# A change to a kernel

A Trainium2 kernel in raw Bass. Each change is traced through the code before it is run; then its result is given, and at the end why.

## The inputs

The reference program's inputs, by name, type and shape:

~~~text
x: float32 [8, 256, 256]
cond_64: float32 [8, 64]
fside_16xSxS_0: float32 [16, 256, 256]
mask_BxS_bk0: bool [8, 256]
L0_cond_wt: float32 [8, 256]
L0_cond_wg: float32 [8, 64]
L0_cond_w_gate: float32 [8, 256, 128]
L0_cond_w_up: float32 [8, 256, 128]
L0_cond_w_down: float32 [8, 128, 256]
L0_cond_sw_gate: float32 [256, 256]
L0_cond_sw_up: float32 [256, 256]
L0_cond_sw_down: float32 [256, 256]
L0_ffn_Wg: float32 [256, 8]
L0_ffn_bg: float32 [8]
L0_ffn_W1: float32 [8, 256, 512]
L0_ffn_b1: float32 [8, 512]
L0_ffn_W2: float32 [8, 512, 256]
L0_ffn_b2: float32 [8, 256]
L1_cond_g_in: float32 [256]
L1_cond_null_attn_bias: float32 [16]
L1_cond_Wq: float32 [256, 1024]
L1_cond_Wkv: float32 [256, 128]
L1_cond_Wo: float32 [1024, 256]
L1_cond_g_out: float32 [256]
L1_ffn_gate_w: float32 [16, 256]
L1_ffn_expert_bias: float32 [16]
L1_ffn_w1: float32 [16, 128, 256]
L1_ffn_b1: float32 [16, 128]
L1_ffn_w2: float32 [16, 256, 128]
L1_ffn_b2: float32 [16, 256]
L1_ffn_w3: float32 [16, 128, 256]
L1_ffn_b3: float32 [16, 128]
L1_ffn_sw1: float32 [256, 256]
L1_ffn_sb1: float32 [256]
L1_ffn_sw2: float32 [256, 256]
L1_ffn_sb2: float32 [256]
L1_ffn_sw3: float32 [256, 256]
L1_ffn_sb3: float32 [256]
~~~

## The kernel

This version passes the check below. Parts that the changes do not touch are left out, as marked.

~~~python
from contextlib import ExitStack
import concourse.bass as bass
from concourse import mybir
F32 = mybir.dt.float32
F16 = mybir.dt.float16
I32 = mybir.dt.int32
U32 = mybir.dt.uint32
U8 = mybir.dt.uint8
ALU = mybir.AluOpType
ACT = mybir.ActivationFunctionType
AX_X = mybir.AxisListType.X
P = 128
BATCH, SEQ, DIM = 8, 256, 256
TOKENS = BATCH * SEQ
TT = TOKENS // P
KD = DIM // P
PAIRS = 2 * TOKENS
RING = 4
ROWS = 8
PAIR = 2
DEEP = 3
ROWS_DEEP = 2 * PAIR * DEEP
HEADS, DH = 16, 64
QT = SEQ // P
# ... lines 25 to 33 left out
NPAIR = HEADS // 2
QUAD = 4
CHUNKS = 2
UNITS = CHUNKS * TT // QUAD
# ... lines 38 to 46 stand in the diff
    return not isinstance(s0, int) or 0 <= s0 + off < n
def wait(eng, sem, value):
    if not isinstance(value, int) or value > 0:
        eng.wait_ge(sem, value)
def steps(eng, n, body, lead, lag, first=RING, by=RING):
# ... lines 52 to 63 left out
    def __init__(self, sem, name, depth=RING, part_of=None):
# ... lines 65 to 73 left out
        self.before = list(ring.count)
# ... lines 75 to 77 left out
        self.after = list(ring.count)
class Stage:
    def __init__(self, sem, name, experts, src, loads, eps):
        self.name, self.E, self.NT, self.src, self.loads, self.eps = name, experts, slot_tiles(experts), src, loads, eps
        self.weights_loaded = sem(f"{name}_weights_loaded")
        self.zeroed = sem(f"{name}_zeroed") if name == "d" else None
        self.tok_turned = sem(f"{name}_tok_turned")
        self.tokT_ready = sem(f"{name}_tokT_ready")
# ... lines 86 to 101 left out
        self.combined = sem(f"{name}_combined")
        self.combine_step = sem(f"{name}_combine_step")
class Ffn:
    def __init__(self, sem, name, n, hw, hk, kind, st, w_in, w_out, b_in, b_out):
        self.name, self.n, self.hw, self.hk, self.kind, self.st = name, n, hw, hk, kind, st
        self.w_in, self.w_out, self.b_in, self.b_out = w_in, w_out, b_in, b_out
        self.turned = sem(f"{name}_turned")
        self.xT_ready = sem(f"{name}_xT_ready")
        self.h_mm = sem(f"{name}_h_mm")
        self.h_pre = sem(f"{name}_h_pre")
        self.h_gate = sem(f"{name}_h_gate") if kind == "leaky" else None
        self.h_ready = sem(f"{name}_h_ready")
# ... lines 114 to 116 left out
        self.y_out = sem(f"{name}_y_out")
class Shared:
    def __init__(self, sem, name, kept, per_quad, x_of, hT, parts, w_in, w_out, b_in):
        self.x_of, self.hT, self.parts, self.w_in, self.w_out, self.b_in = x_of, hT, parts, w_in, w_out, b_in
        self.kept, self.per_quad = kept, per_quad
        self.h_mm = sem(f"{name}_h_mm")
        self.part_ready = sem(f"{name}_part_ready")
        self.h_leaky = sem(f"{name}_h_leaky") if b_in is None else None
        self.h_ready = sem(f"{name}_h_ready")
        self.y_mm = sem(f"{name}_y_mm")
        self.y_out = sem(f"{name}_y_out")
# ... lines 128 to 134 stand in the diff
        self.row_f, self.ends = self.small[:, 160:192], self.small[:, 112:128]
        self.both = region[:, 3 * 256:5 * 256].rearrange("p (c n) -> p c n", c=2)
class Attention:
    def __init__(self, sem, loads):
        self.loads = loads
# ... lines 140 to 159 left out
        self.qr_ready = sem("c_qr_ready")
# ... lines 161 to 163 left out
        self.score_ready = sem("c_score_ready")
# ... lines 165 to 176 left out
def build(nc, io):
    ctx = ExitStack()
    with ctx:
        def sb(name, shape, dt=F32):
            return ctx.enter_context(nc.sbuf_tensor(name, shape, dt))
        def sem(name):
            return ctx.enter_context(nc.semaphore(name))
        def carve(region, sizes):
            at, parts = 0, []
            for n in sizes:
                parts.append(region[:, at:at + n])
                at += n
            return parts
        x2 = sb("x2", [P, TT, DIM])
        acc = sb("acc", [P, TT, DIM])
        region_ac = sb("region_ac", [P, 10784])
        region_bd = sb("region_bd", [P, 22535])
        work = sb("work", [P, 8752])
        a_gu, a_down, a_sgu, a_sdown = carve(region_ac, [4096, 2048, 1024, 512])
        a_gu = a_gu.rearrange("p (e k n) -> p e k n", e=8, k=KD)
        a_down = a_down.rearrange("p (e n) -> p e n", e=8)
        a_sgu = a_sgu.rearrange("p (k n) -> p k n", k=KD)
        a_sdown = a_sdown.rearrange("p (k n) -> p k n", k=2)
        a_xT = x2[:, :, :].rearrange("p t n -> p (t n)")
        a_wr = region_bd[:, 0:DEEP * PAIR * 2 * KD * P].rearrange("p (r n) -> p r n", r=DEEP * PAIR)
        a_hT = region_bd[:, 20480:20480 + 2 * CHUNKS * QUAD * P]
        a_parts = region_bd[:, 14400:14400 + KEPT * 2 * QUAD * P]
# ... lines 204 to 213 left out
        d_w13, d_w2, d_s13, d_s2, d_b13, d_b2, d_sb13, c_kT, _, d_wr = carve(
# ... lines 215 to 218 left out
        d_s13 = d_s13.rearrange("p (k n) -> p k n", k=KD)
        d_s2 = d_s2.rearrange("p (k n) -> p k n", k=2)
# ... lines 221 to 225 left out
        t_raw, t_key, t_tmp, t_oh, t_top, t_den, t_pos, t_dest, t_cmp, t_cnt, t_val, t_row = carve(
            d_tmp, [32, 32, 64, 64, 4, 4, 32, 8, 256, 64, 64, 64])
        t_dest = t_dest.bitcast(U32).rearrange("p (r n) -> p r n", r=2)
# ... lines 229 to 235 stand in the diff
        xr = rows[:, ROWS:ROWS + RING, :]
        sum_rows = rows[:, 0:2 * SUMMED, :].rearrange("p (t c) n -> p t c n", c=2)
        xrT = inner[:, 0:512]
        b_xT, b_hT = carve(inner, [512, 2048])
        xT, hT = carve(inner, [DEEP * PAIR * DIM, RING * PAIR * P])
        logitsT = hT.rearrange("p (r n) -> p r n", r=2)
        xT = xT.rearrange("p (r i k n) -> p r i k n", r=DEEP, i=PAIR, k=KD)
        hT = hT.rearrange("p (r i n) -> p r i n", r=RING, i=PAIR)
# ... lines 244 to 323 left out
        psX = ctx.enter_context(nc.psum_tensor("psX", [P, 512], F32))
        psH = ctx.enter_context(nc.psum_tensor("psH", [P, 2, 512], F32))
        psHT = ctx.enter_context(nc.psum_tensor("psHT", [P, 2, 512], F32))
        psS = (psH, psHT)
        route_raw, route_key, route_tmp = (psH[:, 0, a:a + 32] for a in (400, 432, 464))
        psY = ctx.enter_context(nc.psum_tensor("psY", [P, 512], F32))
        psL = ctx.enter_context(nc.psum_tensor("psL", [P, 512], F32))
        psM = ctx.enter_context(nc.psum_tensor("psM", [P, 512], F32))
        router_x = [b[:, 0:DIM].rearrange("p (k n) -> p k n", k=KD) for b in (psX, psY)]
        pair_x = [b.rearrange("p (i k n) -> p i k n", i=PAIR, k=KD) for b in (psX[:, :], psL[:, :], psHT[:, 0, :])]
        pair_h = [b.rearrange("p (i j n) -> p i j n", i=PAIR, j=2) for b in (psH[:, 0, :], psH[:, 1, :], psHT[:, 1, :])]
        pair_y = [b.rearrange("p (i n) -> p i n", i=PAIR) for b in (psY[:, :], psM[:, :])]
        ffn_x = [b[:, 0:DIM].rearrange("p (k n) -> p k n", k=KD) for b in (psX, psL)]
# ... lines 337 to 343 stand in the diff
        values_x = psX[:, SEQ:SEQ + QT * DH].rearrange("p (i n) -> p i n", i=QT)
        y0_dram = nc.dram_tensor("y0_scratch", [TOKENS, DIM], F32, kind="Internal").ap()
        d_in = nc.dram_tensor("d_rows", [16 * TOKENS, ZROW], F32, kind="Internal").ap()
# ... lines 347 to 359 left out
        def wait_dma(eng, use, s0, off):
            eng.wait_ge(use.sems[off % len(use.sems)], done_dmas(use, s0, off))
# ... lines 362 to 376 left out
        def stage(name, experts, src, loads, eps):
            s = Stage(sem, name, experts, src, 16 * loads, eps)
            s.pair_dram = nc.dram_tensor(f"{name}_pairs", [PAIRS + s.NT * P, DIM], F32, kind="Internal").ap() if name != "a" else None
# ... lines 380 to 392 left out
        A = stage("a", 8, io["x"], 4, 1e-20)
        B = stage("b", 8, y0_dram, 3, 1e-9)
        D = stage("d", 16, None, 13, 1e-10)
        fA = ffn("af", A.NT, 256, 1, "leaky", st=A,
                 w_in=lambda j, k, t: a_wr[:, t % (DEEP * PAIR), k * 2 * P + j * P:k * 2 * P + (j + 1) * P],
                 w_out=lambda j, e: one(a_down, e), b_in=None, b_out=None)
        fB = ffn("bf", B.NT, 512, 4, "gelu", st=B,
                 w_in=lambda j, k, r: b_w1[:, r, (k * 4 + j) * P:(k * 4 + j + 1) * P],
                 w_out=lambda j, e: b_w2[:, bass.ds(e, 1), j, :].rearrange("p o n -> p (o n)"),
                 b_in=lambda e: one(b_b1, e).unsqueeze(2).to_broadcast([P, 4, P]), b_out=lambda e: one(b_b2, e))
# ... lines 403 to 412 stand in the diff
        def d_x_of(k, q):
# ... lines 414 to 422 stand in the diff
        fA.tiles, fD.tiles = (lambda f: lambda p: range(PAIR * p, min(PAIR * p + PAIR, f.n)))(fA), (lambda f: lambda p: range(PAIR * p, min(PAIR * p + PAIR, f.n)))(fD)
        fA.w_ring, fA.w_of = a_wr, lambda e: a_gu[:, bass.ds(e, 1), :, :].rearrange("p o k n -> p (o k n)")
        fD.w_ring, fD.w_of = d_wr, lambda e: d_w13[:, bass.ds(e, 1), :, :].rearrange("p o k n -> p (o k n)")
        fB.w1 = Use(w1_loaded, fB.n)
        rows_loaded = RingOf((w1_loaded, 0, RING), (slots_stored, 0, RING))
        fD.loaded = Use(rows_loaded, fD.n)
        D.slots_stored = Use(rows_gathered, fD.n)
        D.gathered = Use(RingOf((rows_loaded, RING, ROWS)), TT - SUMMED)
        D.summed = Use(RingOf((rows_loaded, 0, SUMMED)), SUMMED)
# ... lines 432 to 526 left out
        def pe_shared_in(pe, sh, i):
            q, c = i // CHUNKS, i % CHUNKS
            pe.wait_ge(sh.kept, sh.per_quad * (q + 1))
            if 2 <= i < KEPT + 2:
                pe.wait_ge(sh.part_ready, sh.parts_after(i - 2))
            elif i >= KEPT + 2:
                pe.wait_ge(sh.h_ready, i - 1)
            for n, bank in enumerate((psH, psHT)):
                at = (n * CHUNKS + c) * P
                for k in range(KD):
                    last = pe.matmul(bank[:, c, :], sh.w_in[:, k, at:at + P], sh.x_of(k, q),
                                     start=(k == 0), stop=(k == KD - 1))
            last.then_inc(sh.h_mm, 1)
        def pe_shared_out(pe, sh, q):
            pe.wait_ge(sh.h_ready, CHUNKS * (q + 1))
            for i in range(QUAD):
                t = QUAD * q + i
                wait(pe, sh.y_out, t - 1)
# ... lines 545 to 548 left out
        def pe_route_and_shared(pe, st):
# ... lines 550 to 552 left out
            pe_shared_in(pe, sh, 1)
            pe_expert_row(pe, st)
# ... lines 555 to 585 stand in the diff
                for t in range(first, last):
# ... lines 587 to 589 left out
            def out(q):
                wait(pe, B.tokT_ready, turned_before[q])
# ... lines 592 to 608 left out
        def act_shared_keep(act, sh, i):
# ... lines 610 to 639 stand in the diff
                    last = nc.scalar.activation(gate_diagonal(own, c), ident[:, :], ACT.Identity, scale=gates[:, c, t:t + 1])
            last.then_inc(sh.part_ready, 1)
        def act_shared_rest_a(act, sh):
            def turned(first, last):
                for t in range(first, last):
                    act.wait_ge(B.tok_turned, t + 1)
                    wait(act, B.logits_done, t - 1)
                    nc.scalar.copy(xrT[:, t % 2, :, :], router_x[t % 2]).then_inc(B.tokT_ready, 1)
# ... lines 648 to 654 left out
        def dve_shared_kept(dve, sh, i):
# ... lines 656 to 683 stand in the diff
                wait(pe, f.xT_ready, p - DEEP + 1)
# ... lines 685 to 689 left out
            def products_in(p):
                pe.wait_ge(f.xT_ready, p + 1)
                wait(pe, f.h_ready, p - DEEP + 1)
# ... lines 693 to 869 left out
        def dve_ffn_pairs(dve, f):
# ... lines 871 to 909 left out
            def homes(p):
                for t in f.tiles(p):
                    dve.wait_ge(*rows_landed(f, 0, t))
                n, t, at = len(f.tiles(p)), PAIR * p, PAIR * p % ROWS
# ... lines 914 to 919 left out
            for p in range(f.outs + 2):
# ... lines 921 to 924 left out
                if p >= 2:
# ... lines 926 to 932 stand in the diff
            dve.wait_ge(st.route_step, st.steps)
        def dve_best_of(dve, st, first, oh, key, top, den):
            v, m, E = nc.vector, HALF, st.E
            part = slice(first, first + m)
# ... lines 937 to 948 left out
        def dve_first_choice(dve, st, first):
            v, E = nc.vector, st.E
            part = slice(first, first + HALF)
# ... lines 952 to 1179 left out
        C = Attention(sem, 16 * 5)
        first_pair = Use(tokens_stored, 1)
        C.blocks_stored = Use(RingOf((tokens_stored, 0, 2)), NPAIR * BATCH)
        C.blocks_loaded = Use(RingOf((tokens_stored, 2, 4)), NPAIR * BATCH)
# ... lines 1184 to 1219 left out
        def pe_out(pe, p, j, b):
            pe.wait_ge(C.o_ready, p + 1)
            if j == 0:
                wait(pe, C.out_raw, 2 * b)
            for i in range(QT):
                last = pe.matmul(psM[:, i * DIM:(i + 1) * DIM], c_oT[:, p % 3, i * P:(i + 1) * P], c_wo[:, j, :],
                                 start=(j == 0 and i == 0), stop=(j == NPAIR - 1), skip_group_check=True)
            last.then_inc(C.wo_mm, 1)
# ... lines 1228 to 1247 left out
        def pe_z_turn(pe, b):
            if b == BATCH - 1:
                pe.wait_ge(D.psx_read, 2 * b - 1)
            elif b == BATCH - 2:
                pe.wait_ge(D.tokT_ready, b)
            else:
                pe.wait_ge(C.v_ready, b + 3)
            pe.wait_ge(D.token_ready, 4 * b + 2)
            for i in range(QT):
                for k in range(KD):
                    last = pe.transpose(rows_x[:, k, i, :], d_stage[:, b % 2, 0, i, k * P:(k + 1) * P], ident[:, :])
            last.then_inc(D.tok_turned, 1)
        def pe_z_logits(pe, b, bank):
            pe.wait_ge(D.tokT_ready, b + 1)
            zT = acc[:, QT * b:QT * b + QT, :].rearrange("p i n -> p (i n)").rearrange("p (k i n) -> p k i n", k=KD, i=QT)
            for i in range(QT):
                for k in range(KD):
                    last = pe.matmul(bank[:, 16 * i:16 * i + 16], zT[:, k, i, :], d_gw[:, k, :], start=(k == 0), stop=(k == KD - 1))
# ... lines 1266 to 1274 stand in the diff
            hot = d_hot[:, b % 2, :]
            earlier, own = hot[:, 0:16], [hot[:, 16 + 32 * c:48 + 32 * c] for c in range(2)]
            pe.matmul(bank[:, 0:32], before16[:, :], own[0], start=True, stop=False, skip_group_check=True)
            pe.matmul(bank[:, 0:32], before16[:, :], own[1], start=False, stop=False, skip_group_check=True)
            for c in range(2):
                pe.matmul(bank[:, 16:32], ones16[:, :], own[c][:, 0:16], start=False, stop=False, skip_group_check=True)
            last = pe.matmul(bank[:, 0:32].rearrange("p (i e) -> p i e", i=QT), ones16[:, :],
                             earlier.unsqueeze(1).to_broadcast([P, QT, 16]), start=False, stop=True, skip_group_check=True)
            if b == BATCH - 1:
                pe.matmul(bank[:, 32:48], ones16[:, :], earlier, start=False, stop=False, skip_group_check=True)
                for c in range(2):
                    for i in range(QT):
                        last = pe.matmul(bank[:, 32:48], ones16[:, :], own[c][:, 16 * i:16 * i + 16], start=False, stop=(c + i == 2),
                                         skip_group_check=True)
            last.then_inc(D.prefix_done, 1)
        def pe_z_tables(pe):
            pe.wait_ge(D.dest_ready, BATCH + 1)
            for j in range(4):
                last = pe.matmul(psL[:, 48 * j:48 * j + 48], t_den[:, j:j + 1].to_broadcast([P, P]), ident[:, 0:48],
# ... lines 1294 to 1310 stand in the diff
                s = p - LAG
                if not (last and j == NPAIR - 1):
# ... lines 1313 to 1330 stand in the diff
                    pe_v_turn(pe, b + 1)
# ... lines 1332 to 1337 stand in the diff
                    pe_out(pe, s - 1, (s - 1) % NPAIR, (s - 1) // NPAIR)
# ... lines 1339 to 1341 left out
        def pe_attention(pe):
# ... lines 1343 to 1351 left out
            batches(pe, pe_batch)
# ... lines 1353 to 1361 stand in the diff
            wait(act, C.kv_mm, b - 1)
            for k in range(KD):
                nc.scalar.activation(c_xnT[:, odd, k, :], rows_x[:, k, :, :].rearrange("p i n -> p (i n)"), ACT.Identity,
                                     scale=g_in[:, k:k + 1]).then_inc(C.xnT_ready, 1)
        def act_normal_rows(act, b):
            act.wait_ge(C.in_shifted, b + 1)
            wait(act, C.xn_turned, b)
            for i in range(QT):
                nc.scalar.activation(c_xn[:, i, :], one(x2[:, :, :], 2 * b + i), ACT.Identity, scale=in_rstd[:, i:i + 1],
                                     bias=in_shift[:, i:i + 1]).then_inc(C.xn_ready, 1)
        def act_out(act, b):
            act.wait_ge(C.out_shifted, b + 1)
            for i in range(QT):
                row = one(acc[:, :, :], 2 * b + i)
                nc.scalar.activation(row, row, ACT.Identity, scale=out_rstd[:, i:i + 1], bias=out_shift[:, i:i + 1]).then_inc(C.z_step, 1)
# ... lines 1377 to 1393 left out
        def act_exp(act, p, j, o):
            act.wait_ge(C.score_ready, 2 * p + ORDER.index(o) + 1)
            wait(act, C.blocks_turned, 3 * (p - 2) + ORDER.index(o) + 1)
            for i, (a, z) in enumerate(((0, KEYS0), (KEYS0, KEYS))):
                nc.scalar.activation(c_p[:, j % 2, o, a:z], c_sc[:, o, a:z], ACT.Exp, scale=-1.0,
                                     bias=c_min[:, o, i:i + 1], accum_out=c_sum[:, j % 2, o, i:i + 1]
                                     ).then_inc(C.p_ready, 1)
        def act_load_d(act, p):
            if p < 8:
                act.dma_start(d_w2[:, 2 * p:2 * p + 2, :], io["d_w2"][:, 2 * p:2 * p + 2, :]).then_inc(D.weights_loaded, 16)
            elif p < 12:
                dst, name = ((d_s13, "d_s13"), (d_s2, "d_s2"), (d_sb13, "d_sb13"), (d_b13, "d_b13"))[p - 8]
                act.dma_start(dst, io[name]).then_inc(D.weights_loaded, 16)
        def act_load_pairs(act, b):
            wait(act, B.combined, 2 * b)
            for i in range(QT):
                act.dma_start(c_gat[:, i, :, :], pair_rows(B, 2 * b + i)).then_inc(C.pairs_loaded, 16)
        def act_zT(act, b):
# ... lines 1412 to 1438 stand in the diff
                    act_rowsT(act, b + 1, 1 - odd)
                if j == (3 if first else 2) and not last:
                    act_normal_rows(act, b + 1)
# ... lines 1442 to 1453 stand in the diff
            act_rowsT(act, 0, 0)
# ... lines 1455 to 1458 left out
            act_queries(act, 2, 2)
# ... lines 1460 to 1466 stand in the diff
                dve.wait_ge(landed, first_pair.after[0] if i == 0 else 16)
# ... lines 1468 to 1470 left out
                nc.vector.scalar_tensor_tensor(out=row, in0=c_gat[:, i, 1, :], scalar=gates[:, 1, i:i + 1], in1=row,
                                               op0=ALU.mult, op1=ALU.add).then_inc(B.combined, 1)
                dve.wait_ge(B.combined, i + 1)
                nc.vector.bn_stats(in_stats[:, i, :], row).then_inc(C.row_step, 1)
        def dve_row_stats(dve, b):
            for i in range(QT):
                nc.vector.bn_stats(in_stats[:, i, :], one(x2[:, :, :], 2 * b + i)).then_inc(C.row_step, 1)
# ... lines 1478 to 1552 left out
        in_sbuf = RouteHome(t_raw, t_key, t_tmp[:, 0:32])
# ... lines 1554 to 1558 left out
        def dve_key(dve, b, bank, home):
            dve.wait_ge(D.logits_done, b + 1)
            dve_settled(dve)
            logits = bank[:, 0:32].rearrange("p (i e) -> p i e", i=QT)
            if home is in_sbuf:
                settling(nc.vector.tensor_copy(home.raw, logits))
            nc.vector.tensor_tensor(home.key, logits, d_eb[:, :].unsqueeze(1).to_broadcast([P, QT, 16]), ALU.add).then_inc(D.psx_read, 1)
# ... lines 1566 to 1673 left out
        def dve_dispatch(dve, b, j, last):
# ... lines 1675 to 1690 stand in the diff
            for j in range(NPAIR):
# ... lines 1692 to 1710 left out
                if j == (2 if first else 1) and not last:
                    dve.wait_ge(B.combined, 2 * b + 4)
                    dve_row_stats(dve, b + 1)
# ... lines 1714 to 1720 stand in the diff
                    dve_out_moments(dve, b - 1)
                    dve_out_variances(dve, b - 1)
        def dve_attention(dve):
            dve.wait_ge(fB.y_out, B.NT)
# ... lines 1725 to 1734 left out
            nc.vector.tensor_copy(c_nullo, psM[:, 0:DIM]).then_inc(C.null_mm, 1)
# ... lines 1736 to 1739 left out
                dve_scores(dve, 0, 0, o)
# ... lines 1741 to 1753 stand in the diff
            dve_chosen(dve, BATCH - 2, in_sbuf)
            dve_dest(dve, BATCH - 2, psM)
# ... lines 1756 to 1799 left out
        def pool_out_rstd(pool, b):
            pool.wait_ge(C.out_var, b + 1)
            pool.tensor_tensor(out_rstd[:, :], out_rstd[:, :], minus_half[:, 0:QT], ALU.pow).then_inc(C.rstd_done, 1)
            pool.tensor_scalar(out_shift[:, :], out_mv[:, :, 0:1].rearrange("p i o -> p (i o)"), -1.0, None, ALU.mult).then_inc(C.rstd_done, 1)
            pool_deviated(pool)
            pool.tensor_tensor(out_shift[:, :], out_shift[:, :], out_rstd[:, :], ALU.mult).then_inc(C.out_shifted, 1)
        def pool_z(pool, b):
            if b == 0:
                pool.wait_ge(D.zeroed, 16)
            if b >= 2:
                for n in range(QT):
                    wait_dma(pool, D.dispatched, 4 * (b - 2), n)
            for i in range(QT):
                pool.tensor_tensor(d_stage[:, b % 2, 0, i, 0:DIM], acc[:, 2 * b + i, :], g_out[:, :], ALU.mult).then_inc(D.token_ready, 1)
        def pool_z_again(pool, b):
            if b >= 2:
                for n in range(QT, 2 * QT):
                    wait_dma(pool, D.dispatched, 4 * (b - 2), n)
            pool.wait_ge(D.token_ready, 4 * b + 2)
            pool.tensor_copy(d_stage[:, b % 2, 1, :, 0:DIM], d_stage[:, b % 2, 0, :, 0:DIM]).then_inc(D.token_ready, 1)
            pool.tensor_copy(d_stage[:, b % 2, :, :, DIM:DIM + 1].rearrange("p c i o -> p c (i o)"), id_d[:, :, 2 * b:2 * b + 2]
                             ).then_inc(D.token_ready, 1)
        def pool_dispatch(pool, b, n):
            if n == 0:
                pool.wait_ge(D.dest_ready, b + 1)
                pool.wait_ge(D.token_ready, 4 * b + 4)
            if n == 0 and b == 0:
                pool.wait_ge(D.zeroed, 16)
            c, i = divmod(n, QT)
            pool.indirect_dma_start(out=d_in, out_offset=bass.IndirectOffsetOnAxis(ap=t_dest[:, b % 2, n:n + 1], axis=0),
                                    in_=d_stage[:, b % 2, c, i, :], in_offset=None).then_inc(D.dispatched.sems[n], 16)
        def pool_batch(pool, b, odd, first, last):
            for j in range(NPAIR):
                p = 8 * b + j
                over = (j + 2) // NPAIR
                for n, o in enumerate(ORDER):
# ... lines 1836 to 1848 left out
                    if j == 4 and n == 0:
# ... lines 1850 to 1865 stand in the diff
                pool.wait_ge(C.loaded, C.loads)
# ... lines 1867 to 1869 left out
            elif n in (2, 4):
                a = (1, KEYS0 + P)[(n - 2) // 2]
                own = c_bias[:, :, a:a + P].rearrange("p h (b k) -> p h b k", b=4)
# ... lines 1873 to 1941 left out
        first = [(a_wt, "a_wt"), (condT, "condT"), (a_wgT, "a_wgT")]
# ... lines 1943 to 2037 left out
        def _(pe):
# ... lines 2039 to 2054 left out
            pe.wait_ge(B.weights_loaded, B.loads)
            pe.wait_ge(B.routed, 2)
            pe.wait_ge(fA.y_out, fA.outs)
            pe_ffn_b(pe, fB)
            pe.wait_ge(fB.y_out, B.NT)
            pe.wait_ge(C.loaded, C.loads)
            pe_attention(pe)
# ... lines 2062 to 2070 stand in the diff
            dve.wait_ge(first_loaded, 16 * len(first))
            for b in range(BATCH):
# ... lines 2073 to 2075 left out
            nc.vector.tensor_copy(lg_g[:, :, :].rearrange("p b e -> p (b e)"), psM[:, 0:64]).then_inc(cond_step, 1)
# ... lines 2077 to 2113 left out
            dve.wait_ge(D.weights_loaded, D.loads + 32)
            dve_ffn_pairs(dve, fD)
            sh, step, v = D.shared, D.combine_step, nc.vector
# ... lines 2117 to 2123 stand in the diff
                    wait_dma(dve, D.gathered, t - u, u)
                    dve.wait_ge(sh.y_out, t + 1)
                    wait_slot_free(dve, out_stored, t - u, u)
                    weighted(D, 0, u, t, x2[:, t, :], x2[:, t, :]).then_inc(step, 1)
                    dve.wait_ge(step, t + 1)
                    weighted(D, 1, u, t, xr[:, u, :], x2[:, t, :]).then_inc(D.combined, 1)
            def shared_last(first, last):
                for t in range(first, last):
# ... lines 2132 to 2151 stand in the diff
    def rows(w):
# ... lines 2153 to 2197 left out
def kernel(**inputs):
# ... lines 2199 to 2203 left out
    for name, a in layout(inputs).items():
        arrays[f"in_{name}"] = a
        io[name] = nc.dram_tensor(f"in_{name}", a.shape, mybir.dt.from_np(a.dtype), kind="ExternalInput").ap()
    io["out"] = nc.dram_tensor("out", (TOKENS, DIM), F32, kind="ExternalOutput").ap()
# ... lines 2208 to 2210 left out
~~~

## The check

Each version is built for the chip and then run in the instruction-level simulator with its race detector on. The run must end, and the outputs must be finite and agree with the reference within bounds. A version can fail by a data race, a semaphore race, a deadlock, NaN or inf, wrong values, a read of memory that it has not written, or a refusal by the build. The simulator fills memory that was never written with NaN and refuses most reads of bytes that still belong to an earlier tile.

## Change 1, to the kernel above

~~~diff
--- before.py
+++ after.py
@@ -38,9 +38,11 @@
 KEPT = 4
 HALF = TT // 2
 ZROW = DIM + 8
-KEPT_AT = (5, 7, 9, 11)
+KEPT_AT = (4, 6, 8, 10, 12, 14, 16, 18)
 SUMMED = 4
 FIRST_ROWS = 12
+LAST_BANKS = 8
+FIRST_HALVES = 4
 def slot_tiles(experts):
     return (PAIRS - experts) // P + experts
 def live(s0, off, n):
@@ -128,7 +130,7 @@
     def parts_after(self, i):
         return 2 * min(i + 1, KEPT) + max(0, i + 1 - KEPT)
     def gated_after(self, i):
-        return self.parts_after(i) if self.b_in is None else 2 * KEPT + i + 1
+        return self.parts_after(i) if self.b_in is None else 2 * UNITS + i + 1
 class Route:
     def __init__(self, carve, region):
         self.lg, self.key, self.tmp, self.oh1, self.oh2, self.sc, self.pos, self.small = carve(region, [256] * 8)
@@ -229,7 +231,8 @@
         d_wr = d_wr.rearrange("p (r n) -> p r n", r=DEEP * PAIR)
         c_x1, c_x2a = carve(d_b2, [8 * PIECE, 8 * PIECE])
         d_b2 = d_b2.rearrange("p (e n) -> p e n", e=16)
-        d_free, d_hT, d_parts = carve(region_ac, [KD * TOKENS, 2 * CHUNKS * QUAD * P, KEPT * 2 * QUAD * P])
+        d_parts = [region_ac[:, a:a + 2 * QUAD * P].rearrange("p (n t) -> p n t", n=2)
+                   for a in (0, 1024, *range(4608, 4608 + 6 * 1024, 1024))]
         rows, inner, ys, gat = carve(work, [ROWS_DEEP * DIM, 2560, RING * DIM, 2048])
         d_rows = rows[:, 0:ROWS * ZROW].rearrange("p (r n) -> p r n", r=ROWS)
         rows = rows.rearrange("p (r n) -> p r n", r=ROWS_DEEP)
@@ -337,7 +340,7 @@
         ffn_h = [psH[:, 0, :], psH[:, 1, :], psHT[:, 0, :], psHT[:, 1, :]]
         quad_x = [b[:, 0:DIM].rearrange("p (k n) -> p k n", k=KD) for b in (psX, psY, psHT[:, 0, :], psHT[:, 1, :])]
         shared_y = [b[:, 0:DIM] for b in (psX, psY)]
-        last_y = [b[:, 0:DIM] for b in (psX, psY, psL, psM)]
+        last_y = [b[:, 0:DIM] for b in (psX, psL, psH[:, 0, :], psH[:, 1, :], psHT[:, 0, :], psHT[:, 1, :], psY, psM)]
         ffn_y = [b[:, 0:DIM] for b in (psY, psM)]
         rows_x = psX[:, :].rearrange("p (k i n) -> p k i n", k=KD, i=QT)
         keys_values_x = psX[:, 0:SEQ]
@@ -403,10 +406,6 @@
         fD = ffn("df", D.NT, 256, 1, "silu", st=D,
                  w_in=lambda j, k, t: d_wr[:, t % (DEEP * PAIR), k * 2 * P + j * P:k * 2 * P + (j + 1) * P],
                  w_out=lambda j, e: one(d_w2, e), b_in=lambda j, e: d_b13[:, j, bass.ds(e, 1)], b_out=lambda e: one(d_b2, e))
-        def shared(name, kept, per_quad, x_of, hT, parts, w_in, w_out, b_in):
-            return Shared(sem, name, kept, per_quad, x_of,
-                          hT.rearrange("p (r c t) -> p r c t", r=2, c=CHUNKS), parts.rearrange("p (r n t) -> p r n t", r=KEPT, n=2),
-                          w_in, w_out, b_in)
         a_xT = a_xT.rearrange("p (k t) -> p k t", k=KD)
         def a_x_of(k, q):
             return a_xT[:, k, q * QUAD * P:(q + 1) * QUAD * P]
@@ -414,9 +413,10 @@
             both = acc[:, QUAD * q:QUAD * q + QUAD, :].rearrange("p t n -> p (t n)")
             return both.rearrange("p (b k n) -> p b k n", b=QUAD // QT, k=KD)[:, :, k, :]
         A.rt, B.rt = rt_a, rt_b
-        A.shared = shared("as", A.tokT_ready, QUAD, a_x_of, a_hT, a_parts, a_sgu, a_sdown, None)
+        A.shared = Shared(sem, "as", A.tokT_ready, QUAD, a_x_of, a_hT.rearrange("p (r c t) -> p r c t", r=2, c=CHUNKS),
+                          a_parts.rearrange("p (r n t) -> p r n t", r=KEPT, n=2), a_sgu, a_sdown, None)
         B.shared = None
-        D.shared = shared("ds", D.tokT_ready, QUAD // QT, d_x_of, d_hT, d_parts, d_s13, d_s2, d_sb13)
+        D.shared = Shared(sem, "ds", D.tokT_ready, QUAD // QT, d_x_of, None, d_parts, d_s13, d_s2, d_sb13)
         B.token_ready, D.token_ready = A.combined, sem("d_token_ready")
         D.dispatched = Use(RingOf((rows_gathered_deep, ROWS, ROWS_DEEP)), 4 * BATCH)
         A.ffn, B.ffn, D.ffn = fA, fB, fD
@@ -555,31 +555,45 @@
             pe_shared_in(pe, sh, 2)
             pe_invert(pe, st)
             pe_shared_in(pe, sh, 3)
+        def pe_shared_half(pe, sh, k, bank, free):
+            i, n = divmod(k, 2)
+            q, c = divmod(i, CHUNKS)
+            pe.wait_ge(sh.kept, sh.per_quad * (q + 1))
+            wait(pe, sh.part_ready, free)
+            at = (n * CHUNKS + c) * P
+            for d in range(KD):
+                last = pe.matmul(bank, sh.w_in[:, d, at:at + P], sh.x_of(d, q), start=(d == 0), stop=(d == KD - 1))
+            last.then_inc(sh.h_mm, 1)
+        def shared_bank(k):
+            return psY[:, :] if k < FIRST_HALVES else (psH, psHT)[k % 2][:, (k // 2) % CHUNKS, :]
+        def pe_shared_halves(pe, first, last):
+            for k in range(first, last):
+                free = k if k < FIRST_HALVES else max(k - 2 * CHUNKS + 1, FIRST_HALVES) if k >= FIRST_HALVES + 2 * CHUNKS else 0
+                pe_shared_half(pe, D.shared, k, shared_bank(k), free)
         def gate_diagonal(own, c):
-            return D.shared.parts[:, c, 1, own * P:(own + 1) * P]
+            return D.shared.parts[c][:, 1, own * P:(own + 1) * P]
         def pe_shared_last(pe, sh, q):
-            pe.wait_ge(sh.h_ready, CHUNKS * (q + 1))
             for i in range(QUAD):
                 t = QUAD * q + i
-                if t >= RING:
-                    pe.wait_ge(sh.y_out, t - RING + 1)
+                if i == 0:
+                    pe.wait_ge(sh.h_ready, CHUNKS * (q + 1))
+                if t == LAST_BANKS - 2:
+                    pe.wait_ge(fD.y_out, fD.outs)
+                if t >= LAST_BANKS:
+                    pe.wait_ge(sh.y_out, t - LAST_BANKS + 1)
                 own = t - (TT - SUMMED)
                 for c in range(CHUNKS):
-                    last = pe.matmul(last_y[t % RING], sh.hT[:, q % 2, c, i * P:(i + 1) * P], sh.w_out[:, c, :],
+                    last = pe.matmul(last_y[t % LAST_BANKS], sh.parts[CHUNKS * q + c][:, 0, i * P:(i + 1) * P], sh.w_out[:, c, :],
                                      start=(c == 0), stop=(c == CHUNKS - 1 and own < 0))
                 if own >= 0:
                     pe.wait_ge(sh.part_ready, sh.gated_after(UNITS - 1) + 1)
                     wait_dma(pe, D.summed, 0, own)
                     for c in range(2):
-                        last = pe.matmul(last_y[t % RING], gate_diagonal(own, c), sum_rows[:, own, c, :], start=False, stop=(c == 1))
+                        last = pe.matmul(last_y[t % LAST_BANKS], gate_diagonal(own, c), sum_rows[:, own, c, :], start=False, stop=(c == 1))
                 last.then_inc(sh.y_mm, 1)
         def pe_shared_rest_d(pe, sh):
-            pe_shared_last(pe, sh, 0)
-            pe_shared_last(pe, sh, 1)
-            for i in range(KEPT, UNITS):
-                pe_shared_in(pe, sh, i)
-            pe_shared_last(pe, sh, 2)
-            pe_shared_last(pe, sh, 3)
+            for q in range(TT // QUAD):
+                pe_shared_last(pe, sh, q)
         def pe_shared_rest_a(pe, sh):
             def turns(first, last):
                 pe.wait_ge(sh.y_out, QUAD * turns_behind[first])
@@ -610,30 +624,26 @@
             c = i % CHUNKS
             act.wait_ge(sh.h_mm, i + 1)
             for n, bank in enumerate((psH, psHT)):
-                part = sh.parts[:, i, n, :]
-                if sh.b_in is None:
-                    nc.scalar.copy(part, bank[:, c, :]).then_inc(sh.part_ready, 1)
-                else:
-                    nc.scalar.activation(part, bank[:, c, :], ACT.Identity, bias=sh.b_in[:, n * CHUNKS + c:n * CHUNKS + c + 1]
-                                         ).then_inc(sh.part_ready, 1)
+                nc.scalar.copy(sh.parts[:, i, n, :], bank[:, c, :]).then_inc(sh.part_ready, 1)
+        def act_shared_halves(act, first, last):
+            sh = D.shared
+            for k in range(first, last):
+                i, n = divmod(k, 2)
+                at = n * CHUNKS + i % CHUNKS
+                act.wait_ge(sh.h_mm, k + 1)
+                nc.scalar.activation(sh.parts[i][:, n, :], shared_bank(k), ACT.Identity, bias=sh.b_in[:, at:at + 1]).then_inc(sh.part_ready, 1)
         def act_shared_silu(act, sh, i):
             if i == 0:
-                act.wait_ge(sh.part_ready, 2 * KEPT)
-            part = sh.parts[:, i, 0, :]
+                act.wait_ge(sh.part_ready, 2 * UNITS)
+            part = sh.parts[i][:, 0, :]
             nc.scalar.activation(part, part, ACT.Silu).then_inc(sh.part_ready, 1)
-        def act_shared_gate(act, sh, i):
-            c = i % CHUNKS
-            act.wait_ge(sh.h_mm, i + 1)
-            act.wait_ge(sh.h_ready, i - KEPT + 1)
-            nc.scalar.activation(sh.parts[:, i - KEPT, 0, :], psH[:, c, :], ACT.Silu, bias=sh.b_in[:, c:c + 1]).then_inc(sh.part_ready, 1)
         def act_shared_y(act, sh, q):
             for t in range(QUAD * q, QUAD * q + QUAD):
                 act.wait_ge(sh.y_mm, t + 1)
                 nc.scalar.copy(acc[:, t, :], shared_y[t % 2]).then_inc(sh.y_out, 1)
         def act_shared_rest_d(act, sh):
-            for i in range(KEPT, UNITS):
-                act_shared_gate(act, sh, i)
             act.wait_ge(D.routed, D.all_routed)
+            act.wait_ge(sh.h_ready, UNITS)
             for own in range(SUMMED):
                 for c in range(2):
                     t = TT - SUMMED + own
@@ -656,28 +666,26 @@
             q, c = i // CHUNKS, i % CHUNKS
             gate, up = sh.parts[:, i, 0, :], sh.parts[:, i, 1, :]
             dve.wait_ge(sh.part_ready, sh.gated_after(i))
-            if sh.b_in is None:
-                nc.vector.scalar_tensor_tensor(out=gate, in0=gate, scalar=0.01, in1=gate, op0=ALU.mult, op1=ALU.max
-                                               ).then_inc(sh.h_leaky, 1)
-                dve.wait_ge(sh.h_leaky, i + 1)
+            nc.vector.scalar_tensor_tensor(out=gate, in0=gate, scalar=0.01, in1=gate, op0=ALU.mult, op1=ALU.max
+                                           ).then_inc(sh.h_leaky, 1)
+            dve.wait_ge(sh.h_leaky, i + 1)
             nc.vector.tensor_tensor(sh.hT[:, q % 2, c, :], gate, up, ALU.mult).then_inc(sh.h_ready, 1)
+        def dve_shared_gated(dve, sh, i):
+            gate, up = sh.parts[i][:, 0, :], sh.parts[i][:, 1, :]
+            dve.wait_ge(sh.part_ready, sh.gated_after(i))
+            nc.vector.tensor_tensor(gate, gate, up, ALU.mult).then_inc(sh.h_ready, 1)
         def dve_shared_new(dve, sh, i):
             q, c = i // CHUNKS, i % CHUNKS
             gate, up, inner, own = psH[:, c, :], psHT[:, c, :], sh.hT[:, q % 2, c, :], sh.parts[:, i - KEPT, 0, :]
             dve.wait_ge(sh.y_mm, QUAD * (q - 1))
-            if sh.b_in is None:
-                dve.wait_ge(sh.h_ready, i - KEPT + 1)
-                dve.wait_ge(sh.h_mm, i + 1)
-                at = KEPT + 2 * (i - KEPT)
-                nc.vector.tensor_scalar(own, gate, 0.01, None, ALU.mult).then_inc(sh.h_leaky, 1)
-                dve.wait_ge(sh.h_leaky, at + 1)
-                nc.vector.tensor_tensor(own, own, gate, ALU.max).then_inc(sh.h_leaky, 1)
-                dve.wait_ge(sh.h_leaky, at + 2)
-                nc.vector.tensor_tensor(inner, own, up, ALU.mult).then_inc(sh.h_ready, 1)
-            else:
-                dve.wait_ge(sh.part_ready, sh.gated_after(i))
-                nc.vector.scalar_tensor_tensor(out=inner, in0=up, scalar=sh.b_in[:, CHUNKS + c:CHUNKS + c + 1], in1=own,
-                                               op0=ALU.add, op1=ALU.mult).then_inc(sh.h_ready, 1)
+            dve.wait_ge(sh.h_ready, i - KEPT + 1)
+            dve.wait_ge(sh.h_mm, i + 1)
+            at = KEPT + 2 * (i - KEPT)
+            nc.vector.tensor_scalar(own, gate, 0.01, None, ALU.mult).then_inc(sh.h_leaky, 1)
+            dve.wait_ge(sh.h_leaky, at + 1)
+            nc.vector.tensor_tensor(own, own, gate, ALU.max).then_inc(sh.h_leaky, 1)
+            dve.wait_ge(sh.h_leaky, at + 2)
+            nc.vector.tensor_tensor(inner, own, up, ALU.mult).then_inc(sh.h_ready, 1)
         def pe_ffn_pairs(pe, f):
             experts = Experts(pe, f)
             def turn(p):
@@ -926,7 +934,7 @@
                     results(p - 2)
                 fetch(p + 1)
                 if f.st is D and p - 1 in KEPT_AT:
-                    dve_shared_kept(dve, D.shared, KEPT_AT.index(p - 1))
+                    dve_shared_gated(dve, D.shared, KEPT_AT.index(p - 1))
         def dve_done(dve, st, ins):
             st.steps += 1
             ins.then_inc(st.route_step, 1)
@@ -1266,9 +1274,7 @@
             last.then_inc(D.logits_done, 1)
         def pe_z_counts(pe, b, bank):
             pe.wait_ge(D.onehot_ready, b + 1)
-            if b == BATCH - 3:
-                pe.wait_ge(C.score_ready, 2 * (NPAIR * BATCH - 1))
-            elif b == BATCH - 2:
+            if b == BATCH - 2:
                 pe.wait_ge(C.out_raw, TT)
             elif b == BATCH - 1:
                 pe.wait_ge(D.psx_read, 2 * b)
@@ -1294,17 +1300,19 @@
                                  start=True, stop=True)
             last.then_inc(D.prefix_done, 1)
         def pe_dispatch_end(pe):
-            sh = D.shared
-            pe.wait_ge(D.weights_loaded, D.loads)
-            pe_shared_in(pe, sh, 0)
+            pe_z_turn(pe, BATCH - 2)
+            pe_shared_halves(pe, 4, 5)
+            pe_z_logits(pe, BATCH - 2, psX)
+            pe_shared_halves(pe, 5, 6)
             pe_z_turn(pe, BATCH - 1)
+            pe_shared_halves(pe, 6, 7)
+            pe_z_logits(pe, BATCH - 1, psL)
             pe_z_counts(pe, BATCH - 2, psM)
-            pe_z_logits(pe, BATCH - 1, psL)
-            pe_shared_in(pe, sh, 1)
+            pe_shared_halves(pe, 7, 9)
             pe_z_counts(pe, BATCH - 1, psM)
-            pe_shared_in(pe, sh, 2)
+            pe_shared_halves(pe, 9, 11)
             pe_z_tables(pe)
-            pe_shared_in(pe, sh, 3)
+            pe_shared_halves(pe, 11, 16)
         def pe_batch(pe, b, odd, first, last):
             for j in range(NPAIR):
                 p = 8 * b + j
@@ -1313,18 +1321,24 @@
                     pe_scores(pe, p + 1, (j + 1) % NPAIR, b + (j + 1) // NPAIR)
                 if s >= 0:
                     pe_sum(pe, s, s % NPAIR, s // NPAIR)
+                if j == 5 and last:
+                    pe.wait_ge(D.weights_loaded, D.loads)
+                    pe.wait_ge(C.qr_ready, NPAIR * BATCH)
+                    pe_shared_halves(pe, 0, 1)
                 if j == 6:
                     pe_out(pe, 8 * b, 0, b)
-                if j == 1 and b >= 3:
+                if j == 6 and last:
+                    pe_shared_halves(pe, 1, 2)
+                if j == 7 and last:
+                    pe_shared_halves(pe, 2, 3)
+                if j == 1 and b >= 3 and not last:
                     pe_z_counts(pe, b - 3, route_key)
-                if j == 2 and b >= 2:
+                if j == (1 if last else 2) and b >= 2:
                     pe_z_turn(pe, b - 2)
-                if j == 3 and b >= 2:
+                if j == 3 and b >= 2 and not last:
                     pe_z_logits(pe, b - 2, route_raw)
-                if j == 6 and last:
+                if j == 5 and last:
                     pe_z_counts(pe, b - 2, route_key)
-                if j == 7 and last:
-                    pe_z_turn(pe, b - 1)
                 if j == 5 and not last:
                     pe_kv(pe, b + 1, 1 - odd)
                 if j == 7 and not last:
@@ -1332,6 +1346,9 @@
                 over = (j + 3) // NPAIR
                 if not (last and over):
                     pe_queries(pe, p + 3, (j + 3) % NPAIR, (odd + over) % 2, b + over)
+                if j == 1 and last:
+                    pe_z_logits(pe, b - 2, route_raw)
+                    pe_z_counts(pe, b - 3, route_key)
                 if j == 4 and not last:
                     pe_rows(pe, b + 1)
                 if s >= 1 and j != 5:
@@ -1353,9 +1370,9 @@
             pairs = NPAIR * BATCH
             for j in range(NPAIR - LAG, NPAIR):
                 pe_sum(pe, pairs - NPAIR + j, j, BATCH - 1)
+                pe_out(pe, pairs - NPAIR + j - 1, j - 1, BATCH - 1)
                 if j == NPAIR - LAG:
-                    pe_z_logits(pe, BATCH - 2, psX)
-                pe_out(pe, pairs - NPAIR + j - 1, j - 1, BATCH - 1)
+                    pe_shared_halves(pe, 3, 4)
             pe_out(pe, pairs - 1, NPAIR - 1, BATCH - 1)
         def act_rowsT(act, b, odd):
             act.wait_ge(C.xn_turned, b + 1)
@@ -1412,27 +1429,33 @@
             act.wait_ge(D.tok_turned, b + 1)
             nc.scalar.copy(acc[:, QT * b:QT * b + QT, :].rearrange("p i n -> p (i n)"), psX[:, :]).then_inc(D.tokT_ready, 1)
         def act_dispatch_end(act):
-            sh = D.shared
-            act_shared_keep(act, sh, 0)
+            act_shared_halves(act, 3, 4)
+            act_zT(act, BATCH - 2)
+            act_shared_halves(act, 4, 5)
+            act_out(act, BATCH - 1)
+            act_shared_halves(act, 5, 6)
             act_zT(act, BATCH - 1)
-            act_shared_keep(act, sh, 1)
-            act_shared_keep(act, sh, 2)
+            act_shared_halves(act, 6, 12)
             act.wait_ge(D.exp_wanted, 1)
             nc.scalar.activation(d_sel[:, :, :], d_sel[:, :, :], ACT.Sigmoid).then_inc(D.exp_done, 1)
             nc.scalar.activation(in_mv[:, :, 0], in_mv[:, :, 0], ACT.Silu).then_inc(D.exp_done, 1)
-            act_shared_keep(act, sh, 3)
+            act_shared_halves(act, 12, 16)
         def act_batch(act, b, odd, first, last):
             for j in range(NPAIR):
                 p = 8 * b + j
                 more = not (last and j == NPAIR - 1)
                 if more:
                     act_exp(act, p + 1, j + 1, ORDER[0])
-                if j == 2 and b >= 2:
+                if j == (1 if last else 2) and b >= 2:
                     act_zT(act, b - 2)
+                if j == 5 and last:
+                    act_shared_halves(act, 0, 1)
                 if not (last and j + 3 >= NPAIR):
                     act_queries(act, p + 3, j + 3)
-                if j == 7 and not first:
+                if j == 7 and not first and not last:
                     act_out(act, b - 1)
+                if j == 6 and last:
+                    act_shared_halves(act, 1, 2)
                 if more:
                     act_exp(act, p + 1, j + 1, ORDER[1])
                 if j == 4 and not last:
@@ -1442,12 +1465,13 @@
                 if j == 3 and not last:
                     act_mask(act, b + 1)
                 act_load_d(act, p)
-                if j == 4 and b + 2 < BATCH:
+                if j == 3 and b + 2 < BATCH:
                     act_load_pairs(act, b + 2)
                 if j == 5 and not last:
                     act_kv(act, b + 1)
                 if j == 7 and last:
-                    act_zT(act, b - 1)
+                    act_shared_halves(act, 2, 3)
+                    act_out(act, b - 1)
         def act_attention(act):
             nc.scalar.activation(a_wgT[:, :], a_wgT[:, :], ACT.Exp)
             act_normal_rows(act, 0)
@@ -1460,7 +1484,6 @@
             for o in ORDER:
                 act_exp(act, 0, 0, o)
             batches(act, act_batch)
-            act_out(act, BATCH - 1)
         def dve_first_batch(dve):
             for i, landed in enumerate((first_pair.sems[0], C.pairs_loaded)):
                 row = x2[:, i, :]
@@ -1675,16 +1698,16 @@
             if j == 1 and b >= 3:
                 dve_dest(dve, b - 3, route_key)
                 dve_counted(dve, b - 3)
-            if j == 3 and b >= 2:
+            if j == (1 if last else 3) and b >= 2:
                 dve_key(dve, b - 2, route_raw, in_psum)
                 dve_best(dve, b - 2, 0, in_psum)
-            if j == 5 and b >= 2:
+            if j == (3 if last else 5) and b >= 2:
                 dve_onehot(dve, b - 2, 0, in_psum)
                 dve_best(dve, b - 2, 1, in_psum)
-            if j == (5 if last else 7) and b >= 2:
+            if j == (3 if last else 7) and b >= 2:
                 dve_onehot(dve, b - 2, 1, in_psum)
                 dve_chosen(dve, b - 2, in_psum)
-            if j == 7 and last:
+            if j == 5 and last:
                 dve_dest(dve, b - 2, route_key)
                 dve_counted(dve, b - 2)
         def dve_batch(dve, b, odd, first, last):
@@ -1714,7 +1737,7 @@
                     dve.wait_ge(C.row_step, 4 * b + 6)
                     dve_row_moments(dve, b + 1)
                     dve_row_variances(dve, b + 1)
-                if j == 5 and not first:
+                if j == (7 if last else 5) and not first:
                     dve.wait_ge(C.out_raw, 2 * b)
                     dve_out_stats(dve, b - 1)
                     dve.wait_ge(C.out_step, 4 * b - 2)
@@ -1741,13 +1764,13 @@
             batches(dve, dve_batch)
             for j in range(NPAIR - LAG, NPAIR):
                 dve_o(dve, NPAIR * (BATCH - 1) + j, j)
-            dve_key(dve, BATCH - 2, psX, in_sbuf)
             dve_out_raw(dve, BATCH - 1)
             dve.wait_ge(C.out_raw, 2 * BATCH)
             dve_out_stats(dve, BATCH - 1)
             dve.wait_ge(C.out_step, 4 * BATCH - 2)
             dve_out_moments(dve, BATCH - 1)
             dve_out_variances(dve, BATCH - 1)
+            dve_key(dve, BATCH - 2, psX, in_sbuf)
             for c in range(2):
                 dve_best(dve, BATCH - 2, c, in_sbuf)
                 dve_onehot(dve, BATCH - 2, c, in_sbuf)
@@ -1850,16 +1873,15 @@
                         pool_add_bias(pool, b)
                     if j in (4, 5) and b >= 3:
                         pool_dispatch(pool, b - 3, 2 * (j - 4) + n)
-                    if j == 6 and n == 1 and not first:
+                    if j == 6 and n == 1 and last:
+                        for m in range(2 * QT):
+                            pool_dispatch(pool, b - 2, m)
+                    if (j, n) == ((7, 0) if last else (6, 1)) and not first:
                         pool_out_rstd(pool, b - 1)
                     if j == 7 and n == 1 and not first:
                         pool.wait_ge(C.z_step, 2 * b)
                         pool_z(pool, b - 1)
-                    if j == 7 and n == 1 and not first:
                         pool_z_again(pool, b - 1)
-                    if j == 7 and n == 1 and last:
-                        for m in range(2 * QT):
-                            pool_dispatch(pool, b - 2, m)
         def pool_biases(pool, t):
             n = t - RING - 20
             if n == 0:
@@ -2062,9 +2084,8 @@
             pe_dispatch_end(pe)
             pe.wait_ge(D.routed, 2)
             pe.wait_ge(D.weights_loaded, D.loads + 32)
-            pe.wait_ge(D.shared.part_ready, D.shared.parts_after(KEPT - 1))
+            pe.wait_ge(D.shared.part_ready, 2 * UNITS)
             pe_ffn_pairs(pe, fD)
-            pe.wait_ge(fD.y_out, fD.outs)
             pe_shared_rest_d(pe, D.shared)
         @block.vector
         def _(dve):
@@ -2117,7 +2138,7 @@
             def with_shared(first, last):
                 for t in range(first, last):
                     dve.wait_ge(sh.y_mm, t + 1)
-                    v.tensor_tensor(x2[:, t, :], x2[:, t, :], last_y[t % RING], ALU.add).then_inc(sh.y_out, 1)
+                    v.tensor_tensor(x2[:, t, :], x2[:, t, :], last_y[t % LAST_BANKS], ALU.add).then_inc(sh.y_out, 1)
             def results_last(first, last):
                 for t in range(first, last):
                     u = t % RING
@@ -2132,20 +2153,10 @@
                     u = t % RING
                     dve.wait_ge(sh.y_mm, t + 1)
                     wait_slot_free(dve, out_stored, t - u, u)
-                    v.tensor_tensor(xr[:, u, :], x2[:, t, :], last_y[u], ALU.add).then_inc(D.combined, 1)
+                    v.tensor_tensor(xr[:, u, :], x2[:, t, :], last_y[t % LAST_BANKS], ALU.add).then_inc(D.combined, 1)
             dve.wait_ge(C.x_biased, TT)
-            with_shared(0, 8)
-            dve_shared_new(dve, sh, 4)
-            results_last(0, 2)
-            dve_shared_new(dve, sh, 5)
-            results_last(2, 5)
-            dve_shared_new(dve, sh, 6)
-            results_last(5, 8)
-            dve_shared_new(dve, sh, 7)
-            with_shared(8, 10)
-            results_last(8, 10)
-            with_shared(10, 12)
-            results_last(10, 12)
+            with_shared(0, TT - SUMMED)
+            results_last(0, TT - SUMMED)
             shared_last(12, 16)
 def layout(inputs):
     import numpy as np
~~~

### Trace

1. Hunks in order.
- Constants: `KEPT_AT` becomes eight values; `LAST_BANKS = 8` and `FIRST_HALVES = 4` are new.
- `gated_after` uses `2 * UNITS`. `d_parts` becomes eight 1024-column views of `region_ac`; `d_hT` goes.
- `last_y` lists eight banks. The two `Shared` objects are built directly.
- PE gains `pe_shared_half` and `pe_shared_halves`; `pe_shared_last` reads the parts. ACT gains `act_shared_halves`, DVE gains `dve_shared_gated`.
- `pe_z_counts` loses its `C.score_ready` wait. `pe_dispatch_end`, `pe_batch` and the tail of `pe_attention` are reordered.
- `act_batch`: `act_out(b - 1)` of the last batch follows half 2; the final `act_out` moves to `act_dispatch_end`; `act_load_pairs` moves to j 3.
- DVE: last-batch routing moves to j 1, 3, 5; output statistics to j 7; `dve_key(BATCH - 2)` goes below the last statistics.
- Pool: dispatch of batch 5 at j 6, `pool_out_rstd(6)` at (7, 0). The final DVE loop is flattened.

2. Space. Each part is 2·4·128 = 1024 columns, and the last starts at 4608 + 5·1024 = 9728 and ends at 10752, within 10784. Parts 0 and 1 (columns 0 to 2047) are written while attention still runs. The owners of those columns are declared in left-out lines, so their liveness is open.

3. Half banks. Halves 0 to 3 use psY; half k waits `part_ready` ≥ k, so each waits for the previous reader. Half 0 also waits `C.qr_ready` 64. Half 4 uses psH bank 0, half 5 psHT bank 0, half 6 psH bank 1, half 7 psHT bank 1. Half 8 returns to half 4's bank and waits max(8 - 3, 4) = 5, which counts parts 0 to 4. Half 15 waits 12, covering half 11. These agree.

4. Can half 4 meet a DVE read of `route_key`, also in psH bank 0? Half 4 follows `pe_z_turn(6)`, which waits `D.token_ready` 26. That comes from `pool_z(6)`, after Pool's `dispatch(5)` waited `D.dest_ready` 6, and after `z_step` 14, which leads back to DVE's variances at j 7. The routing read at j 5 precedes that in the DVE queue, strict FIFO in the Trainium skill's PSUM page.

5. Removed wait `C.score_ready` 126. Formerly counts(5) at j 6 came one step after `dve_chosen(5)` at j 5. Now chosen(5) is at j 3 and counts(5) at j 5, the same two-step distance as chosen at j 7 and counts at the next j 1. The score buffers' own waits are left out, so this is plausible but not fully closed.

6. Last batch, deadlock? At j 1 PE runs turn(5), queries(60), logits(5), counts(4). logits waits `tokT_ready` 6, from ACT's zT(5), which follows `act_exp(58, ORDER[0])`. DVE's dest(4) waits for counts(4). A cycle needs dest(4) ahead of scores(58, ORDER[0]); that position is left out. At j 5, half 0 waits for queries of j 4 and loads; counts(5) then frees dest(5). No printed cycle.

7. Dispatch end. ACT: half 3, zT(6), half 4, `act_out(7)`, half 5, zT(7), halves 6 to 11, then `exp_wanted`. PE: turn(6), half 4, logits(6), half 5, turn(7), and onward. Half 11 now sits behind `pe_z_tables`, which waits `dest_ready` 9. If DVE awaited `exp_done` before that ninth increment, ACT and PE would lock. Sigmoid of `d_sel` looks like gate work, but the lines are left out.

8. Gating counts. 16 halves give `part_ready` 16, silu i gives 17 + i, and `dve_shared_gated` waits 16 + i + 1. The diagonals wait `h_ready` 8, so the up halves of parts 0 and 1 have been read; their increment makes 25, the value PE awaits. The caller of `act_shared_silu` is left out; it must make eight calls.

9. `pe_shared_last`. t = 0 to 5 use psX, psL, psH and psHT. The D pairs' last products waited on `xT_ready`, and results on `h_ready`, so those banks appear drained. t = 6 and 7 use psY and psM after `fD.y_out`. t = 8 waits `y_out` 1, t = 15 waits 8; DVE supplies 12. `results_last` waits `sh.y_out` t + 1 before reading `x2`. This part closes.

10. `act_load_pairs(b + 2)` at j 3 waits `B.combined` 2b + 4, the value DVE itself awaits at j 2 in the first batch and at j 1 in the later ones. It closes.

11. Moved `dve_key(6, psX)`. What did its wait also order? It waits `D.logits_done` 7, hence `tokT_ready` 7, turn(6), `token_ready` 26, `pool_z(6)`, and so `C.z_step` 14: both instructions of `act_out(6)` done. Before the change this stood ahead of `dve_out_raw(7)`, stats(7), moments(7) and variances(7).

12. Now the statistics of batch 7 run first. Which data do they share? `act_out(6)` reads `scale=out_rstd[:, i:i + 1]`; Pool raises `out_rstd` in place to minus one half, so its input comes from the preceding variance step. `pool_out_rstd(6)` also reads `out_mv`. All are single copies without a batch index.

13. Does another path order `act_out(6)` before variances(7)? `dve_out_raw(7)` depends on the last `pe_out`. PE before it ran half 3, which waits `part_ready` 3, set by ACT's half 2. In the new ACT order `act_out(act, b - 1)` follows half 2. The last exponentials are issued at j 6, earlier still. ACT's half 3 comes after `act_out(6)`, but no attention instruction awaits it. `C.out_raw` and `C.out_step` are DVE's own. So no printed wait orders the ACT read of `out_rstd` before the DVE write.

14. `out_shift` is safe: Pool writes it for batch 7 only after its own `z_step` 14 wait. `out_mv` has the same gap as `out_rstd`: Pool's read at (7, 0) is not awaited by DVE on the printed lines. The bodies of `dve_out_moments` and `dve_out_variances` are left out; an explicit `z_step` wait there would close both. In earlier batches a whole batch of exponentials supplied the order, so such a wait was not needed.

15. Weighing. The bank rotation, counts and final loop hold. The strongest suspicion is the lost order between `act_out(6)` (and `pool_out_rstd(6)`) and DVE's statistics of batch 7, a race on `out_rstd` and `out_mv` that a detector would report even if timing hides it. Behind it rank possible deadlocks in left-out lines: the eight silu calls and `exp_done`. The forecast is a data race, with moderate confidence because the deciding function bodies are not printed.

Verdict before the run: it fails with a data race (chance of passing: 42 in 100).

### Result

The version failed with a semaphore race.

~~~text
SemaphoreRace: Pool (I-5290) waits for semaphore $126 rows_gathered8 >= 128, which can be met by Pool (I-5253) (incremented it to 128) and also by Pool (I-5273) (incremented it to 144): on hardware the wait may pass after either.
~~~

## Trying a fix

The message: Pool's wait for `rows_gathered8` >= 128 is met by increments to 128 and 144. `D.dispatched` starts at ring entry 8, its n = 0 semaphore. The uses before it likely leave 48; `dispatch(4)` makes 48 + 5*16 = 128, `dispatch(5)` 144. `pool_z(6)` waits for batch 4. The change issues `dispatch(5)` at j 6, before that wait at j 7, and it awaits no batch 4 DMA; previously it followed `pool_z_again`. Each batch 5 dispatch must therefore wait for its batch 4 predecessor. All four semaphores have the slip. Waiting inside the moved loop keeps its place. Moving `dve_key` likely lost another order, steps 11 to 14 of the trace: `C.z_step` 14 before batch 7's moments restores it.

~~~diff
--- before.py
+++ after.py
@@ -1767,4 +1767,5 @@
             dve_out_raw(dve, BATCH - 1)
             dve.wait_ge(C.out_raw, 2 * BATCH)
+            dve.wait_ge(C.z_step, 2 * (BATCH - 1))
             dve_out_stats(dve, BATCH - 1)
             dve.wait_ge(C.out_step, 4 * BATCH - 2)
@@ -1876,4 +1877,5 @@
                     if j == 6 and n == 1 and last:
                         for m in range(2 * QT):
+                            wait_dma(pool, D.dispatched, 4 * (b - 3), m)
                             pool_dispatch(pool, b - 2, m)
                     if (j, n) == ((7, 0) if last else (6, 1)) and not first:
~~~

Each increment to 144 now follows the increment to 128, so the later waits in `pool_z(6)` and `pool_z_again(6)` are unambiguous. Batch 4 is already issued at j 4 and 5, so no cycle arises. `C.z_step` 14 needs only `act_out(6)`, whose inputs precede the DVE tail. Left-out bank users, the removed `C.score_ready` wait and `exp_done` remain as risks that the first fault may have hidden. Chance of passing: 66 in 100.

The patched version passed the check.

The run confirms that waiting per `m` cures the semaphore race; the patched version was not run on a chip. The `C.z_step` wait, guessed from left-out bodies and never tested alone, may be more order than needed.

## Why change 1 failed

The rule, from the message and the Trainium skill's DMA page: when two DMAs in flight share a semaphore, early engine completions of the second can fill the first's count. `pool_z` could then overwrite `d_stage` slot 0 while an engine still reads batch 4's rows, so a chip can be harmed too. Before change 1 the waits in `pool_z` and `pool_z_again` came ahead of the next dispatches.

The trace in hindsight. Step 1 listed "dispatch of batch 5 at j 6", but no later step followed its semaphore. Step 4 even used the new order, `pool_z(6)` after `dispatch(5)`, looking only at `D.dest_ready` and `z_step`. The printed `wait_dma(pool, D.dispatched, 4 * (b - 2), n)` and `.then_inc(D.dispatched.sems[n], 16)` were the lines to set side by side.

Steps 11 to 15 named a race on `out_rstd` and `out_mv`. The failing run did not report it, and the patched version adds a `C.z_step` wait there, so its pass does not show that the race was real. Step 13's "no printed wait" could not carry a forecast, with `dve_out_moments` and `dve_out_variances` unread. Step 14's claim that earlier exponentials supplied the order was not established.

The deadlocks feared in steps 7 and 15 did not appear in the passing run. The bank waits of step 3 and the counts of steps 8 and 9 recount correctly, but the "parts 0 to 4" of step 3 are halves 0 to 4.

To carry over. When a DMA issue is moved ahead of other work on its queue, check every later wait on the same semaphore. An increment that such a wait does not count must be ordered after the wait, or after the increments that the wait counts. Waiting for the earlier DMA's count before the next DMA on that semaphore is issued gives this order.
